# A change to a kernel

A Trainium2 kernel in raw Bass for eight cores. Each change is traced through the code before it is run; then its result is given, and at the end why.

## The inputs

From the reference program:

~~~python
kernel_name = 'mk_seq_preln_d1_jaxref_1024_af4056'
def setup_inputs(seed: int = 0):
    np.random.seed(seed)
    _w = jnp.asarray
    def _L0_attn_setup():
        import jax, jax.numpy as jnp
        import numpy as np
        import math
        HIDDEN = 1024
        HEADS = 16
        HEAD = HIDDEN // HEADS
        B, N = (2, 2048)
        NEG_INF = -10000.0
        key = jax.random.key(seed)
        k1, k2, k3, k4, k5 = jax.random.split(key, 5)
        s = 1.0 / math.sqrt(HIDDEN)
        return {'encodings': jax.random.normal(k1, (B, N, HIDDEN), dtype=jnp.float32), 'attn_w': jax.random.uniform(k2, (3 * HIDDEN, HIDDEN), minval=-s, maxval=s, dtype=jnp.float32), 'attn_b': jax.random.uniform(k3, (3 * HIDDEN,), minval=-s, maxval=s, dtype=jnp.float32), 'out_w': jax.random.uniform(k4, (HIDDEN, HIDDEN), minval=-s, maxval=s, dtype=jnp.float32), 'out_b': jax.random.uniform(k5, (HIDDEN,), minval=-s, maxval=s, dtype=jnp.float32)}
    _L0_attn_in = _L0_attn_setup()
    def _L0_ffn_setup():
        import jax, jax.numpy as jnp
        import numpy as np
        D_MODEL = 1024
        M = 64
        INNER = 16
        key = jax.random.key(seed)
        ks = jax.random.split(key, 9)
        def init(k, shape, fan_in):
            bound = 1.0 / np.sqrt(fan_in)
            return jax.random.uniform(k, shape, jnp.float32, -bound, bound)
        x = jax.random.normal(ks[0], (16, 4096, D_MODEL), dtype=jnp.float32)
        Win = init(ks[1], (D_MODEL, M), D_MODEL)
        bin_ = init(ks[2], (M,), D_MODEL)
        W1 = init(ks[3], (M, INNER), 1)
        b1 = init(ks[4], (M, INNER), 1)
        W2 = init(ks[5], (M, INNER), INNER)
        b2 = init(ks[6], (M,), INNER)
        Wout = init(ks[7], (M, D_MODEL), M)
        bout = init(ks[8], (D_MODEL,), M)
        return {'x': x, 'Win': Win, 'bin_': bin_, 'W1': W1, 'b1': b1, 'W2': W2, 'b2': b2, 'Wout': Wout, 'bout': bout}
    _L0_ffn_in = _L0_ffn_setup()
    _d = {
        "L0_attn_encodings": _L0_attn_in["encodings"],
        "L0_attn_attn_w": _L0_attn_in["attn_w"],
        "L0_attn_attn_b": _L0_attn_in["attn_b"],
        "L0_attn_out_w": _L0_attn_in["out_w"],
        "L0_attn_out_b": _L0_attn_in["out_b"],
        "L0_ffn_Win": _L0_ffn_in["Win"],
        "L0_ffn_bin_": _L0_ffn_in["bin_"],
        "L0_ffn_W1": _L0_ffn_in["W1"],
        "L0_ffn_b1": _L0_ffn_in["b1"],
        "L0_ffn_W2": _L0_ffn_in["W2"],
        "L0_ffn_b2": _L0_ffn_in["b2"],
        "L0_ffn_Wout": _L0_ffn_in["Wout"],
        "L0_ffn_bout": _L0_ffn_in["bout"],
    }
    _x0 = _d["L0_attn_encodings"]
    _d["L0_attn_encodings"] = jax.random.normal(jax.random.fold_in(jax.random.key(seed), 1), (32, 2048, 1024), dtype=_x0.dtype)
    del _x0
    return _d
~~~

## The kernel

This version passes the check below. Parts that the changes do not touch are left out, as marked.

~~~python
import numpy as np
import ml_dtypes
import concourse.bass as bass
import concourse.mybir as mybir
from concourse.bass_utils import run_bass_kernel_spmd
from contextlib import ExitStack
from collections import namedtuple
F32 = mybir.dt.float32
BF16 = mybir.dt.bfloat16
AF = mybir.ActivationFunctionType
ALU = mybir.AluOpType
NSEQ = 4
T = 2048
D = 1024
NH = 16
NP = 8
NG = 4
QB = 512
Step = namedtuple("Step", "kind i a b half")
PSF_KINDS = ("QK", "V", "T1", "T2", "CT", "OP", "SC", "FC", "WO", "BR")
def rounds_of(i):
    nkt = 4 * (i % NG + 1)
    return [(i, u, k0, k0 == 0, k0 + 2 == nkt) for u in range(NP) for k0 in range(0, nkt, 2)]
def tokens(i, nst):
    epi, nx = i - 1, i + 1
    has_n, has_e = nx < nst, 0 <= epi < nst
    C, H = [], []
    def chain(kind, st, a=0, b=0, need=0, side=()):
        C.append((kind, st, a, b, need, list(side)))
    def short(kind, st, a, b, need, side=()):
        H.append((kind, st, a, b, need, list(side)))
    def ls1(t):
        return [("LS", nx, 0, t)] if has_n else []
    def xb(t):
        return [("XB", epi, t, 0)] if has_e else []
    if i == 0:
# ... lines 37 to 44 left out
        lead = len(C)
        C[lead - 8][5].extend(ls1(0) + ls1(1) + [("LR", nx, 0, 0)])
        C[lead - 7][5].extend([("LN", nx, 0, 0)])
        for r in range(2):
            chain("BR", 0, r, 0)
    elif i < nst:
        extra = [ls1(0), ls1(1) + ([("LR", nx, 0, 0)] if has_n else []),
                 xb(0) + ([("LN", nx, 0, 0)] if has_n else []), xb(1)]
        for t in range(4):
            chain("V", i, t, 1, side=extra[t])
        chain("QK", i, 7, 0, side=xb(2))
        chain("QK", i, 7, 1, side=xb(3))
        lead = len(C)
    else:
        lead = 0
    op0 = len(C)
    if has_e:
        for t in range(4):
            for r in range(2):
                chain("OP", epi, t, r)
            C[-1][5].append(("LS", epi, 1, t))
        C[op0 + 3][5].append(("LR", epi, 1, 0))
        C[op0 + 4][5].append(("LN", epi, 1, 0))
        C[op0 + 7][5].append(("LR", epi, 1, 1))
    if has_n:
        for t in range(4):
            for h in range(2):
                side = []
                if h == 1:
                    if t < 2:
                        side.append(("LX", nx, t + 2, 0))
                    elif nx + 1 < nst:
                        side.append(("LX", nx + 1, t - 2, 0))
                    if t == 0:
                        side += [("LN", nx, 0, 1), ("LS", nx, 0, 2)]
                    elif t == 1:
                        side += [("LS", nx, 0, 3), ("LR", nx, 0, 1), ("LN", nx, 0, 2)]
                    elif t == 2:
                        side += [("LN", nx, 0, 3)]
                short("T1", nx, t, h, lead + (2 * t if has_e else 0), side)
    nt1 = len(H)
    if has_n:
        for u in range(3):
            for k in range(2):
                chain("QK", nx, u, k, need=nt1)
    if has_e:
        for t in range(4):
            for h in range(2):
                side = [("LN", epi, 1, t + 1)] if h == 1 and t < 3 else []
                short("T2", epi, t, h, op0 + (6, 7, 9, 10)[t] if has_n else op0 + 8, side)
        chain("SC", epi, need=len(H), side=[("RE", epi, j, 0) for j in range(0 if has_n else 8)])
    v0 = len(C)
    if has_n:
        for t in range(4):
            chain("V", nx, t, 0, need=nt1,
                  side=[("RE", epi, 2 * t + j, 0) for j in range(2)] if has_e else [])
    if has_e:
        chain("FC", epi)
        for t in range(4):
            for r in range(2):
                short("WO", epi, t, r, len(C) + (t if has_n else 0))
    if has_n:
        for u in range(3, 7):
            for k in range(2):
                chain("QK", nx, u, k, need=nt1)
    return C, H
SHORT_NS = {"T1": 240, "T2": 240, "CT": 240, "WO": 216}
CHAIN_NS = 1730
def plan(nst):
    out = []
    def add(kind, i, a=0, b=0, half=-1):
        out.append(Step(kind, i, a, b, half))
    def put(tok, which=None):
        kind, st, a, b, _, side = tok
        if which is None:
            add(kind, st, a, b, 2)
        else:
            add(kind, st, a, b, which)
        if which in (None, 1):
            for k in side:
                add(*k)
    for t in range(4):
        add("LX", 0, t)
    for t in range(4):
# ... lines 129 to 131 left out
        if t == 1:
            add("LN", 0, 0, 0)
    for t in range(4):
        for h in range(2):
            add("T1", 0, t, h, 2)
        if t < 3:
            add("LN", 0, 0, t + 1)
        if t < 2:
            add("LX", 1, t)
    for k in range(2):
        add("QK", 0, 0, k, 2)
    for t in range(4):
        add("V", 0, t, 0, 2)
# ... lines 145 to 147 left out
    for i in range(nst + 1):
        C, H = tokens(i, nst)
        total = len(C) * CHAIN_NS
        rs = rounds_of(i) if i < nst else []
        if i >= 1:
            for t in range(4):
                add("LXR", i - 1, t)
            for t in range(4 if i == nst else 0):
                add("XB", i - 1, t)
        nc_, nh, halfway, spent = 0, 0, False, 0.0
        wts = [1.0 + (0.5 if r[3] else 0.0) for r in rs]
        acc = 0.0
        pend = None
        def take_short():
            nonlocal nh
            if nh < len(H) and H[nh][4] <= nc_:
                put(H[nh])
                nh += 1
                return True
            return False
        def take_half():
            nonlocal nc_, halfway, spent
            if nc_ >= len(C) or C[nc_][4] > nh:
                return False
            put(C[nc_], 1 if halfway else 0)
            spent += CHAIN_NS / 2
            if halfway:
                nc_ += 1
            halfway = not halfway
            return True
        for m, (_, u, k0, first, last) in enumerate(rs):
# ... lines 179 to 182 left out
            if first and (i > 0 or u > 0):
                add("CT", *((i, u - 1) if u else (i - 1, 7)), 0, 2)
            else:
                take_short()
            if first and spent < acc * total - CHAIN_NS / 4:
                take_half()
            add("A", i, n)
            while spent < acc * total - CHAIN_NS / 4:
                if not take_half() and not take_short():
                    break
            n += 1
        if i == nst:
            add("CT", i - 1, 7, 0, 2)
        while nc_ < len(C) or nh < len(H):
            if not take_short():
                assert take_half(), (i, nc_, nh)
        assert not halfway
    return out
class Waiter:
    def __init__(self, engine):
        self.engine = engine
        self.seen = {}
    def wait_ge(self, sem, value):
        if value > self.seen.get(sem.num, 0):
            self.engine.wait_ge(sem, value)
            self.seen[sem.num] = value
def build_program(nseq=NSEQ):
    nc = bass.Bass(target_bir_lowering=False, dynamic_dma_scratch_size=8192)
    def din(name, shape, dt=F32):
        return nc.dram_tensor(name, shape, dt, kind="ExternalInput").ap()
    x_h = din("x", [nseq, T, D])
    out_h = nc.dram_tensor("out", [nseq, T, D], F32, kind="ExternalOutput").ap()
# ... lines 215 to 227 left out
    ident_h = din("ident", [128, 128], BF16)
    tril_h = din("tril", [128, 128], BF16)
    nst = nseq * NG
    steps = plan(nst)
    rounds = [r for i in range(nst) for r in rounds_of(i)]
    with ExitStack() as st:
        def sb(name, shape, dt):
            return st.enter_context(nc.sbuf_tensor(name, shape, dt))
# ... lines 236 to 242 left out
        s_v = sb("s_v", [128, 16 * NH * 65], BF16)
        s_q = sb("s_q", [128, NP * QB], BF16)
        s_xlnT = sb("s_xlnT", [128, 8 * QB], BF16)
        s_ct = [sb(f"s_ct{i}", [128, 8 * QB], BF16) for i in range(2)]
# ... lines 247 to 249 left out
        s_xln = [sb(f"s_xln{i}", [128, 1024], BF16) for i in range(2)]
        s_combn = sb("s_combn", [128, 512], BF16)
# ... lines 252 to 254 left out
        s_id = sb("s_id", [128, 128], BF16)
# ... lines 256 to 263 left out
        s_mv = [sb(f"s_mv{i}", [128, 8], F32) for i in range(2)]
        s_rs = [sb(f"s_rs{i}", [128, 4], F32) for i in range(2)]
        s_rc = sb("s_rc", [128, 8], F32)
        psS = st.enter_context(nc.psum_tensor("psS", [128, 2048], F32))
        psO = st.enter_context(nc.psum_tensor("psO", [128, 1024], F32))
        psF = [st.enter_context(nc.psum_tensor(f"psF{i}", [128, 512], F32)) for i in range(2)]
# ... lines 270 to 283 left out
        def masked_kts(i, k0):
            return [kt for kt in (k0, k0 + 1) if kt >= 4 * (i % NG)]
# ... lines 286 to 289 left out
        def on_act(s):
            return s.kind in ("QK", "V") and s.i % NG in (1, 2) and s.i > 0
        def sem(name):
            return st.enter_context(nc.semaphore(name))
        full = [sem(f"psF{f}_full") for f in range(2)]
        free = [sem(f"psF{f}_free") for f in range(2)]
        scored, expd, masked = sem("scored"), sem("expd"), sem("masked")
        attended, recipd, normed = sem("attended"), sem("recipd"), sem("normed")
# ... lines 298 to 301 left out
        xlnd = [sem(f"xln{k}") for k in range(2)]
        relud, biased = sem("relud"), sem("biased")
        consts, init = sem("consts_in"), sem("init_done")
# ... lines 305 to 312 left out
        def tok0(i):
            return divmod(i, NG)[0], divmod(i, NG)[1] * QB
        def half_cols(buf, h, t):
            return buf[:, 4 * h * QB:4 * (h + 1) * QB].rearrange("p (c t) -> p c t", c=4)[
                :, :, t * 128:(t + 1) * 128]
        def psum_ready(w, key):
            w.wait_ge(full[bank[key]], nth[key] + 1)
        def out_of_psum(w, key):
            w.wait_ge(free[bank[key]], nth[key] + 1)
        def x_source(i, t):
            return (s_xr[t], ld_xr[t], 16) if i == 0 and t >= 2 else (
                s_xl[t % 2], ld_xl[t % 2], 16 * (1 if i == 0 else 2 * i + t // 2))
        def sync(e):
            w = Waiter(e)
            for s in steps:
                i, t = s.i, s.a
                if s.kind == "LX":
                    dst, arrived, _ = x_source(i, t)
                    if i == 1 and t < 2:
                        w.wait_ge(xlnd[0], 2 * t + 2)
                    elif i >= 1:
                        w.wait_ge(xlnd[0], 8 * i + 2 * t - 2 if t >= 2 else 8 * i - 8 + 2 * t + 6)
                    sq, o = tok0(i)
                    e.dma_start(dst[:, :], x_h[sq, o + t * 128:o + (t + 1) * 128, :]).then_inc(arrived, 16)
                elif s.kind == "LXR":
                    if i == 0:
# ... lines 339 to 341 left out
                        else:
                            w.wait_ge(xlnd[0], 2 * t + 2)
# ... lines 344 to 347 left out
                elif s.kind == "WO" and s.b == 1:
# ... lines 349 to 352 left out
            for t in range(4):
                w.wait_ge(stored[t], 16 * nst)
        def tensor(e):
            w = Waiter(e)
            def chain(s, f, lhs, rhs, rows=128):
                for c in range(0 if s.half != 1 else 4, 8 if s.half != 0 else 4):
                    mm = e.matmul(psF[f][0:rows, :], lhs(c), rhs(c), start=c == 0, stop=c == 7,
                                  skip_group_check=True)
                    if c == 7:
                        mm.then_inc(full[f], 1)
            def transposes(f, buf, h):
                pf = psF[f][:, :].bitcast(BF16)
                for c in range(4):
                    cc = 4 * h + c
                    mm = e.transpose(pf[:, c * 128:(c + 1) * 128], buf[:, cc * 128:(cc + 1) * 128], s_id[:, :])
                mm.then_inc(full[f], 1)
            w.wait_ge(consts, 16 * 7)
            for s in steps:
# ... lines 371 to 393 left out
                elif s.kind == "A":
# ... lines 395 to 404 left out
                    for j in range(2):
# ... lines 406 to 412 left out
                        P = s_probs[(a % 2) * 2 + j]
                        for hi in range(2):
                            hh = 2 * u + hi
                            for t in range(m, 4):
                                mm = e.matmul(psO[:, hi * 512 + t * 65:hi * 512 + (t + 1) * 65],
# ... lines 418 to 420 left out
                                              stop=last and j == 1 and t == 3, skip_group_check=True)
                    mm.then_inc(attended, 1)
                elif s.kind == "QK":
                    if i == 0 and s.half != 1:
                        w.wait_ge(ld_wqk[a], 16)
                    for t in range(4):
                        for h in range(2):
                            out_of_psum(w, ("T1", i, t, h))
# ... lines 429 to 431 left out
                elif s.kind == "V":
                    if i == 0 and s.half != 1:
                        w.wait_ge(ld_wv[b], 16)
                    for h in range(2):
                        out_of_psum(w, ("T1", i, a, h))
                    chain(s, f, lambda c: s_xlnT[:, c * QB + a * 128:c * QB + (a + 1) * 128],
                          lambda c: s_wv[:, b * 4096 + c * 512:b * 4096 + (c + 1) * 512])
                elif s.kind == "T1" or s.kind == "T2":
                    k = 0 if s.kind == "T1" else 1
                    w.wait_ge(xlnd[k], 8 * i + 2 * a + b + 1)
                    transposes(f, s_xln[k], b)
                elif s.kind == "CT":
                    w.wait_ge(normed, 2 * (i * NP + a + 1))
                    transposes(f, s_combn, 0)
                elif s.kind == "OP":
                    for u in range(NP):
                        out_of_psum(w, ("CT", i, u, 0))
# ... lines 449 to 451 left out
                elif s.kind == "SC":
                    for t in range(4):
                        for h in range(2):
                            out_of_psum(w, ("T2", i, t, h))
# ... lines 456 to 479 left out
        def evacuate(e, w, s):
            i, a, b = s.i, s.a, s.b
            key = s[:4]
            f = bank[key]
            act = on_act(s)
            if s.kind == "QK":
                dst = (s_k[:, a * T + (i % NG) * QB:a * T + (i % NG + 1) * QB] if b
                       else s_q[:, a * QB:(a + 1) * QB])
                bias = s_bqk[:, a + 8 * b:a + 8 * b + 1]
                w.wait_ge(consts, 16 * 7)
                psum_ready(w, key)
                if act:
                    e.activation(dst, psF[f][:, :], AF.Identity, bias=bias).then_inc(free[f], 1)
                else:
                    e.tensor_scalar(dst, psF[f][:, :], bias, None, ALU.add).then_inc(free[f], 1)
                return
            if s.kind == "V":
                tt = (i % NG) * 4 + a
                dst = s_v[:, (tt * NH + 8 * b) * 65:(tt * NH + 8 * b + 8) * 65].rearrange(
                    "p (h l) -> p h l", l=65)[:, :, 0:64]
                src = psF[f][:, :].rearrange("p (h l) -> p h l", l=64)
            else:
                src = psF[f][:, :].bitcast(BF16)[:, 0:512]
                if s.kind == "CT":
                    dst = s_ct[i % 2][:, a * QB:(a + 1) * QB]
                else:
                    dst = half_cols(s_xlnT if s.kind == "T1" else s_ct[i % 2], b, a)
                    src = src.rearrange("p (c t) -> p c t", c=4)
            psum_ready(w, key)
            if act:
                e.copy(dst, src).then_inc(free[f], 1)
            else:
                e.tensor_copy(dst, src).then_inc(free[f], 1)
        def vector(e):
            w = Waiter(e)
# ... lines 515 to 519 left out
            for s in steps:
                i, a, b = s.i, s.a, s.b
                key = s[:4]
                if s.kind == "A":
# ... lines 524 to 528 left out
                    for hi in range(2):
                        ov = psO[:, hi * 512:hi * 512 + 260].rearrange("p (t l) -> p t l", l=65)
                        e.reciprocal(s_rc[:, hi * 4:hi * 4 + 4].unsqueeze(2), ov[:, :, 64:65]).then_inc(recipd, 1)
                    if unit:
                        psum_ready(w, ("CT", *divmod(unit - 1, NP), 0))
                    for hi in range(2):
                        ov = psO[:, hi * 512:hi * 512 + 260].rearrange("p (t l) -> p t l", l=65)
                        rc = s_rc[:, hi * 4:hi * 4 + 4].unsqueeze(2)
                        dst = s_combn[:, :].rearrange("p (t h l) -> p t h l", t=4, h=2)[:, :, hi, :]
                        w.wait_ge(recipd, 2 * unit + hi + 1)
                        e.tensor_tensor(dst, ov[:, :, 0:64], rc.broadcast_to([128, 4, 64]),
                                        ALU.mult).then_inc(normed, 1)
                elif s.kind == "LS":
                    if a:
# ... lines 543 to 546 left out
                    for h in range(2):
                        if a:
                            out_of_psum(w, ("OP", i, b, h))
                        e.bn_stats(s_st[a][:, b * 12 + h * 6:b * 12 + h * 6 + 6],
                                   src[:, h * 512:(h + 1) * 512]).then_inc(stat[a], 1)
                        nstat[a] += 1
                    w.wait_ge(stat[a], nstat[a])
                    e.bn_aggr(s_mv[a][:, b * 2:b * 2 + 2], s_st[a][:, b * 12:b * 12 + 12]).then_inc(mean[a], 1)
                elif s.kind == "LN":
                    src = s_xr[b] if a else x_source(i, b)[0]
                    w.wait_ge(rstd[a], 2 * i + b // 2 + 1)
                    for h in range(2):
                        if b:
                            psum_ready(w, ("T2" if a else "T1", i, b - 1, h))
                        elif i:
                            psum_ready(w, ("T2" if a else "T1", i - 1, 3, h))
                        e.tensor_scalar(s_xln[a][:, h * 512:(h + 1) * 512], src[:, h * 512:(h + 1) * 512],
                                        s_mv[a][:, b * 2:b * 2 + 1], s_rs[a][:, b:b + 1],
                                        ALU.subtract, ALU.mult).then_inc(xlnd[a], 1)
                elif s.half == 0:
                    continue
                elif s.kind in ("QK", "V", "T1", "T2", "CT"):
                    if not on_act(s):
                        evacuate(e, w, s)
                elif s.kind == "OP" or s.kind == "WO":
                    xr = s_xr[a][:, b * 512:(b + 1) * 512]
                    w.wait_ge(biased, 8 * i + 2 * a + b + 1)
                    psum_ready(w, key)
                    e.tensor_tensor(xr, psF[bank[key]][:, :], xr, ALU.add).then_inc(free[bank[key]], 1)
                elif s.kind == "SC":
                    if i:
                        w.wait_ge(relud, 8 * i)
                    w.wait_ge(consts, 16 * 7)
                    psum_ready(w, key)
                    e.tensor_scalar(s_s[:, :], psF[bank[key]][:, :], s_bin[:, 0:1], None,
                                    ALU.add).then_inc(free[bank[key]], 1)
                elif s.kind == "FC":
                    if i:
# ... lines 585 to 587 left out
                    e.tensor_scalar(s_g[0:64, :], psF[bank[key]][0:64, :], s_b2[:, 0:1], None,
                                    ALU.add).then_inc(free[bank[key]], 1)
                elif s.kind == "BR":
                    psum_ready(w, key)
                    e.tensor_copy(s_ob[:, a * 512:(a + 1) * 512],
                                  psF[bank[key]][:, :]).then_inc(free[bank[key]], 1)
        def scalar(e):
            w = Waiter(e)
            e.dma_start(s_id[:, :], ident_h).then_inc(consts, 16)
            for dst, src in ((s_tril, tril_h), (s_bqk, bqk_h), (s_w1, w1_h), (s_b1, b1_h), (s_bin, bin_h),
                             (s_b2, b2_h)):
                e.dma_start(dst[:, :], src).then_inc(consts, 16)
            for s in steps:
                i, a, b = s.i, s.a, s.b
                if s.kind == "S":
                    _, u, k0, _, _ = rounds[a]
                    for j in range(2):
                        c0 = max(0, k0 + j - 4 * (i % NG)) * 128
                        pv = s_probs[(a % 2) * 2 + j][:, :].rearrange("p (h c) -> p h c", h=2)
                        sv = psS[:, j * 1024:(j + 1) * 1024].rearrange("p (h c) -> p h c", h=2)
                        if a >= 2:
                            w.wait_ge(attended, a - 1)
                        w.wait_ge(scored, 2 * a + j + 1)
                        e.activation(pv[:, :, c0:512], sv[:, :, c0:512], AF.Exp, bias=0.0,
                                     scale=0.125).then_inc(expd, 1)
                elif s.kind == "LR":
                    w.wait_ge(init, 1)
                    w.wait_ge(mean[a], 4 * i + 2 * b + 2)
                    var = s_mv[a][:, b * 4:b * 4 + 4].rearrange("p (j k) -> p j k", k=2)[:, :, 1:2]
                    rs = s_rs[a][:, 2 * b:2 * b + 2]
                    e.activation(rs.unsqueeze(2), var, AF.Ln, bias=s_eps[:, 0:1]).then_inc(lnd[a], 1)
                    w.wait_ge(lnd[a], 2 * i + b + 1)
                    e.activation(rs, rs, AF.Exp, scale=-0.5).then_inc(rstd[a], 1)
                elif s.kind == "RE":
                    out_of_psum(w, ("SC", i, 0, 0))
                    w.wait_ge(consts, 16 * 7)
                    e.activation(s_ct[i % 2][:, a * QB:(a + 1) * QB], s_s[:, :], AF.Relu,
                                 bias=s_b1[:, a:a + 1], scale=s_w1[:, a:a + 1]).then_inc(relud, 1)
                elif s.kind in ("QK", "V", "T1", "T2", "CT") and s.half != 0 and on_act(s):
                    evacuate(e, w, s)
        def gpsimd(e):
            w = Waiter(e)
            def wqk(u):
                e.dma_start(s_wqk[:, u * 2048:(u + 1) * 2048], wqk_h[u]).then_inc(ld_wqk[u], 16)
            def wv(r):
                e.dma_start(s_wv[:, r * 4096:(r + 1) * 4096], wv_h[r]).then_inc(ld_wv[r], 16)
            wqk(0)
            wv(0)
            for u in range(1, 4):
                wqk(u)
            wv(1)
            for u in range(4, 8):
                wqk(u)
            for r in range(2):
                e.dma_start(s_ow[:, r * 4096:(r + 1) * 4096], ow_h[r]).then_inc(ld_ow[r], 16)
            e.dma_start(s_win[:, :].rearrange("p (c f) -> p c f", c=8),
                        win_h.rearrange("(c p) f -> p c f", c=8)).then_inc(ld_ffn, 16)
            e.dma_start(s_fmat[:, :].rearrange("p (c f) -> p c f", c=8),
                        fmat_h.rearrange("(c p) f -> p c f", c=8)).then_inc(ld_ffn, 16)
            e.dma_start(s_wout[:, :], wout_h).then_inc(ld_ffn, 16)
            e.dma_start(bvb[:, 0:8], bv_h).then_inc(ld_row, 16)
            e.dma_start(obr[0:1, 0:1024], ob_h).then_inc(ld_row, 16)
            w.wait_ge(consts, 16 * 7)
            for s in steps:
                i, a, b = s.i, s.a, s.b
                if s.kind == "S":
                    _, u, k0, _, _ = rounds[a]
                    g = i % NG
                    for j in range(2):
                        m = k0 + j - 4 * g
                        if m < 0:
                            continue
                        pv = s_probs[(a % 2) * 2 + j][:, :].rearrange("p (h c) -> p h c", h=2)
                        dg = pv[:, :, m * 128:(m + 1) * 128]
                        tri = s_tril[:, :].unsqueeze(1).broadcast_to([128, 2, 128])
                        w.wait_ge(expd, 2 * a + j + 1)
                        e.tensor_tensor(dg, dg, tri, ALU.mult).then_inc(masked, 1)
                elif s.kind == "XB":
                    for r in range(2):
                        out_of_psum(w, ("BR", 0, r, 0))
                    w.wait_ge(ld_xr[a], 16 * (i + 1 + (a >= 2)))
                    for h in range(2):
                        c = slice(h * 512, (h + 1) * 512)
                        e.tensor_tensor(s_xr[a][:, c], s_xr[a][:, c], s_ob[:, c], ALU.add).then_inc(biased, 1)
# ... lines 672 to 677 left out
def prep_inputs(inputs):
# ... lines 679 to 697 left out
        np.stack([wq, wk], axis=3).transpose(2, 1, 0, 3, 4).reshape(NP, 128, 2048))
    def by_half(w):
        return np.ascontiguousarray(
            w.reshape(8, 128, 2, 512).transpose(2, 1, 0, 3).reshape(2, 128, 4096))
    bqk = np.ascontiguousarray(
        np.concatenate([ab[q_rows].reshape(8, 128), ab[k_rows].reshape(8, 128)], axis=0).T)
    def halves(w):
        return np.ascontiguousarray(
            np.concatenate([w[:, 0::2], w[:, 1::2]], axis=0).astype(np.float32))
# ... lines 707 to 712 left out
    return {
# ... lines 714 to 723 left out
        "ident": np.eye(128, dtype=ml_dtypes.bfloat16),
        "tril": (kk[:, None] <= kk[None, :]).astype(ml_dtypes.bfloat16),
    }
def kernel(**inputs):
    x = np.asarray(inputs["L0_attn_encodings"])
    shared = prep_inputs(inputs)
    nc = build_program(NSEQ)
    in_maps = []
    for core in range(8):
        m = dict(shared)
        m["x"] = np.ascontiguousarray(x[core * NSEQ:(core + 1) * NSEQ])
        in_maps.append(m)
    res = run_bass_kernel_spmd(nc, in_maps, core_ids=list(range(8)))
    return np.concatenate([r["out"] for r in res.results], axis=0)
~~~

## The check

Each version is built for the chip and then run in the instruction-level simulator with its race detector on. The run must end, and the outputs must be finite and agree with the reference within bounds. A version can fail by a data race, a semaphore race, a deadlock, NaN or inf, wrong values, a read of memory that it has not written, or a refusal by the build. The simulator fills memory that was never written with NaN and refuses most reads of bytes that still belong to an earlier tile.

## Change 1, to the kernel above

~~~diff
--- before.py
+++ after.py
@@ -17,7 +17,7 @@
 NG = 4
 QB = 512
 Step = namedtuple("Step", "kind i a b half")
-PSF_KINDS = ("QK", "V", "T1", "T2", "CT", "OP", "SC", "FC", "WO", "BR")
+PSF_KINDS = ("QK", "V", "OP", "SC", "FC", "WO", "BR")
 def rounds_of(i):
     nkt = 4 * (i % NG + 1)
     return [(i, u, k0, k0 == 0, k0 + 2 == nkt) for u in range(NP) for k0 in range(0, nkt, 2)]
@@ -25,14 +25,10 @@
     epi, nx = i - 1, i + 1
     has_n, has_e = nx < nst, 0 <= epi < nst
     C, H = [], []
-    def chain(kind, st, a=0, b=0, need=0, side=()):
-        C.append((kind, st, a, b, need, list(side)))
-    def short(kind, st, a, b, need, side=()):
-        H.append((kind, st, a, b, need, list(side)))
-    def ls1(t):
-        return [("LS", nx, 0, t)] if has_n else []
-    def xb(t):
-        return [("XB", epi, t, 0)] if has_e else []
+    def chain(kind, st, a=0, b=0, side=()):
+        C.append((kind, st, a, b, 0, list(side)))
+    def after(n, *side):
+        C[min(n, len(C) - 1)][5].extend(side)
     if i == 0:
         for u in (1, 2, 3):
             for k in range(2):
@@ -43,17 +39,13 @@
             for k in range(2):
                 chain("QK", 0, u, k)
         lead = len(C)
-        C[lead - 8][5].extend(ls1(0) + ls1(1) + [("LR", nx, 0, 0)])
-        C[lead - 7][5].extend([("LN", nx, 0, 0)])
         for r in range(2):
             chain("BR", 0, r, 0)
     elif i < nst:
-        extra = [ls1(0), ls1(1) + ([("LR", nx, 0, 0)] if has_n else []),
-                 xb(0) + ([("LN", nx, 0, 0)] if has_n else []), xb(1)]
         for t in range(4):
-            chain("V", i, t, 1, side=extra[t])
-        chain("QK", i, 7, 0, side=xb(2))
-        chain("QK", i, 7, 1, side=xb(3))
+            chain("V", i, t, 1)
+        for k in range(2):
+            chain("QK", i, 7, k)
         lead = len(C)
     else:
         lead = 0
@@ -62,65 +54,55 @@
         for t in range(4):
             for r in range(2):
                 chain("OP", epi, t, r)
-            C[-1][5].append(("LS", epi, 1, t))
-        C[op0 + 3][5].append(("LR", epi, 1, 0))
-        C[op0 + 4][5].append(("LN", epi, 1, 0))
-        C[op0 + 7][5].append(("LR", epi, 1, 1))
-    if has_n:
-        for t in range(4):
-            for h in range(2):
-                side = []
-                if h == 1:
-                    if t < 2:
-                        side.append(("LX", nx, t + 2, 0))
-                    elif nx + 1 < nst:
-                        side.append(("LX", nx + 1, t - 2, 0))
-                    if t == 0:
-                        side += [("LN", nx, 0, 1), ("LS", nx, 0, 2)]
-                    elif t == 1:
-                        side += [("LS", nx, 0, 3), ("LR", nx, 0, 1), ("LN", nx, 0, 2)]
-                    elif t == 2:
-                        side += [("LN", nx, 0, 3)]
-                short("T1", nx, t, h, lead + (2 * t if has_e else 0), side)
-    nt1 = len(H)
     if has_n:
         for u in range(3):
             for k in range(2):
-                chain("QK", nx, u, k, need=nt1)
+                chain("QK", nx, u, k)
+    sc = len(C)
     if has_e:
-        for t in range(4):
-            for h in range(2):
-                side = [("LN", epi, 1, t + 1)] if h == 1 and t < 3 else []
-                short("T2", epi, t, h, op0 + (6, 7, 9, 10)[t] if has_n else op0 + 8, side)
-        chain("SC", epi, need=len(H), side=[("RE", epi, j, 0) for j in range(0 if has_n else 8)])
-    v0 = len(C)
+        chain("SC", epi)
     if has_n:
         for t in range(4):
-            chain("V", nx, t, 0, need=nt1,
-                  side=[("RE", epi, 2 * t + j, 0) for j in range(2)] if has_e else [])
+            chain("V", nx, t, 0)
     if has_e:
         chain("FC", epi)
         for t in range(4):
             for r in range(2):
-                short("WO", epi, t, r, len(C) + (t if has_n else 0))
+                H.append(("WO", epi, t, r, len(C) + (t if has_n else 0), []))
     if has_n:
         for u in range(3, 7):
             for k in range(2):
-                chain("QK", nx, u, k, need=nt1)
+                chain("QK", nx, u, k)
+    if has_n:
+        first = lead - 6
+        after(first, ("LS", nx, 0, 0), ("LS", nx, 0, 1), ("LR", nx, 0, 0))
+        after(first + 1, ("LN", nx, 0, 0), ("LX", nx, 2, 0))
+        after(first + 2, ("LN", nx, 0, 1), ("LX", nx, 3, 0))
+        after(lead - 1, ("T1", nx, 0, 0), ("T1", nx, 1, 0), ("LS", nx, 0, 2), ("LS", nx, 0, 3), ("LR", nx, 0, 1))
+        after(lead + 1, ("LN", nx, 0, 2), ("T1", nx, 2, 0))
+        after(lead + 2, ("LN", nx, 0, 3), ("T1", nx, 3, 0))
+        if nx + 1 < nst:
+            after(lead + 4, ("LX", nx + 1, 0, 0), ("LX", nx + 1, 1, 0))
+    if has_e:
+        for t in range(4):
+            after(max(lead - 5, 0) + t, ("XB", epi, t, 0))
+            after(op0 + 2 * t + 1, ("LS", epi, 1, t))
+        after(op0 + 3, ("LR", epi, 1, 0))
+        after(op0 + 4, ("LN", epi, 1, 0), ("T2", epi, 0, 0), ("LN", epi, 1, 1), ("T2", epi, 1, 0))
+        after(op0 + 7, ("LR", epi, 1, 1))
+        after(min(op0 + 8, sc - 1), ("LN", epi, 1, 2), ("T2", epi, 2, 0), ("LN", epi, 1, 3), ("T2", epi, 3, 0))
+        for j in range(8):
+            after(sc + (j // 2 if has_n else 0), ("RE", epi, j, 0))
     return C, H
-SHORT_NS = {"T1": 240, "T2": 240, "CT": 240, "WO": 216}
 CHAIN_NS = 1730
 def plan(nst):
     out = []
-    def add(kind, i, a=0, b=0, half=-1):
+    def add(kind, i, a=0, b=0, half=2):
         out.append(Step(kind, i, a, b, half))
-    def put(tok, which=None):
+    def put(tok, which=2):
         kind, st, a, b, _, side = tok
-        if which is None:
-            add(kind, st, a, b, 2)
-        else:
-            add(kind, st, a, b, which)
-        if which in (None, 1):
+        add(kind, st, a, b, which)
+        if which:
             for k in side:
                 add(*k)
     for t in range(4):
@@ -129,19 +111,15 @@
         add("LS", 0, 0, t)
         if t % 2:
             add("LR", 0, 0, t // 2)
-        if t == 1:
-            add("LN", 0, 0, 0)
+            for q in (t - 1, t):
+                add("LN", 0, 0, q)
+                add("T1", 0, q)
+    for t in range(2):
+        add("LX", 1, t)
+    for k in range(2):
+        add("QK", 0, 0, k)
     for t in range(4):
-        for h in range(2):
-            add("T1", 0, t, h, 2)
-        if t < 3:
-            add("LN", 0, 0, t + 1)
-        if t < 2:
-            add("LX", 1, t)
-    for k in range(2):
-        add("QK", 0, 0, k, 2)
-    for t in range(4):
-        add("V", 0, t, 0, 2)
+        add("V", 0, t, 0)
     flat = [r for i in range(nst) for r in rounds_of(i)]
     add("S", 0, 0)
     n = 0
@@ -152,12 +130,9 @@
         if i >= 1:
             for t in range(4):
                 add("LXR", i - 1, t)
-            for t in range(4 if i == nst else 0):
-                add("XB", i - 1, t)
         nc_, nh, halfway, spent = 0, 0, False, 0.0
         wts = [1.0 + (0.5 if r[3] else 0.0) for r in rs]
         acc = 0.0
-        pend = None
         def take_short():
             nonlocal nh
             if nh < len(H) and H[nh][4] <= nc_:
@@ -167,7 +142,7 @@
             return False
         def take_half():
             nonlocal nc_, halfway, spent
-            if nc_ >= len(C) or C[nc_][4] > nh:
+            if nc_ >= len(C):
                 return False
             put(C[nc_], 1 if halfway else 0)
             spent += CHAIN_NS / 2
@@ -180,22 +155,18 @@
             take_short()
             if n + 1 < len(flat):
                 add("S", flat[n + 1][0], n + 1)
-            if first and (i > 0 or u > 0):
-                add("CT", *((i, u - 1) if u else (i - 1, 7)), 0, 2)
-            else:
-                take_short()
-            if first and spent < acc * total - CHAIN_NS / 4:
+            if spent < acc * total - CHAIN_NS / 4 and first:
                 take_half()
             add("A", i, n)
+            if last:
+                add("CT", i, u)
             while spent < acc * total - CHAIN_NS / 4:
-                if not take_half() and not take_short():
+                if not take_half():
                     break
             n += 1
-        if i == nst:
-            add("CT", i - 1, 7, 0, 2)
         while nc_ < len(C) or nh < len(H):
             if not take_short():
-                assert take_half(), (i, nc_, nh)
+                take_half()
         assert not halfway
     return out
 class Waiter:
@@ -207,7 +178,7 @@
             self.engine.wait_ge(sem, value)
             self.seen[sem.num] = value
 def build_program(nseq=NSEQ):
-    nc = bass.Bass(target_bir_lowering=False, dynamic_dma_scratch_size=8192)
+    nc = bass.Bass(target_bir_lowering=False, dynamic_dma_scratch_size=4096)
     def din(name, shape, dt=F32):
         return nc.dram_tensor(name, shape, dt, kind="ExternalInput").ap()
     x_h = din("x", [nseq, T, D])
@@ -225,7 +196,6 @@
     b2_h = din("b2", [64, 1])
     fmat_h = din("fmat", [D, 64])
     wout_h = din("wout_aug", [65, D])
-    ident_h = din("ident", [128, 128], BF16)
     tril_h = din("tril", [128, 128], BF16)
     nst = nseq * NG
     steps = plan(nst)
@@ -247,12 +217,11 @@
         s_probs = [sb(f"s_probs{i}", [128, 1024], BF16) for i in range(4)]
         s_xl = [sb(f"s_xl{i}", [128, 1024], F32) for i in range(2)]
         s_xr = [sb(f"s_xr{i}", [128, 1024], F32) for i in range(4)]
-        s_xln = [sb(f"s_xln{i}", [128, 1024], BF16) for i in range(2)]
-        s_combn = sb("s_combn", [128, 512], BF16)
+        s_xln = [[sb(f"s_xln{i}{k}", [128, 1024], BF16) for k in range(2)] for i in range(2)]
+        s_combn = [sb(f"s_combn{k}", [128, 512], BF16) for k in range(2)]
         s_g = sb("s_g", [65, 512], BF16)
         s_s = sb("s_s", [128, 512], F32)
         s_ob = sb("s_ob", [128, 1024], BF16)
-        s_id = sb("s_id", [128, 128], BF16)
         s_tril = sb("s_tril", [128, 128], BF16)
         s_bqk = sb("s_bqk", [128, 16], F32)
         s_w1 = sb("s_w1", [128, 8], F32)
@@ -301,6 +270,9 @@
         rstd = [sem(f"rstd{k}") for k in range(2)]
         xlnd = [sem(f"xln{k}") for k in range(2)]
         relud, biased = sem("relud"), sem("biased")
+        xt_in = [sem(f"xlnT_from{k}") for k in range(2)]
+        x2t_in = [sem(f"x2lnT_from{k}") for k in range(2)]
+        ct_in = [sem(f"ct_from{k}") for k in range(2)]
         consts, init = sem("consts_in"), sem("init_done")
         ld_xl = [sem(f"xl{t}_in") for t in range(2)]
         ld_xr = [sem(f"xr{t}_in") for t in range(4)]
@@ -312,9 +284,8 @@
         blk = st.enter_context(nc.Block())
         def tok0(i):
             return divmod(i, NG)[0], divmod(i, NG)[1] * QB
-        def half_cols(buf, h, t):
-            return buf[:, 4 * h * QB:4 * (h + 1) * QB].rearrange("p (c t) -> p c t", c=4)[
-                :, :, t * 128:(t + 1) * 128]
+        def token_cols(buf, t):
+            return buf[:, :].rearrange("p (c t) -> p c t", c=8)[:, :, t * 128:(t + 1) * 128]
         def psum_ready(w, key):
             w.wait_ge(full[bank[key]], nth[key] + 1)
         def out_of_psum(w, key):
@@ -329,9 +300,9 @@
                 if s.kind == "LX":
                     dst, arrived, _ = x_source(i, t)
                     if i == 1 and t < 2:
-                        w.wait_ge(xlnd[0], 2 * t + 2)
+                        w.wait_ge(xlnd[0], t + 1)
                     elif i >= 1:
-                        w.wait_ge(xlnd[0], 8 * i + 2 * t - 2 if t >= 2 else 8 * i - 8 + 2 * t + 6)
+                        w.wait_ge(xlnd[0], 4 * i + t - 1)
                     sq, o = tok0(i)
                     e.dma_start(dst[:, :], x_h[sq, o + t * 128:o + (t + 1) * 128, :]).then_inc(arrived, 16)
                 elif s.kind == "LXR":
@@ -340,11 +311,33 @@
                             for r in range(2):
                                 psum_ready(w, ("BR", 0, r, 0))
                         else:
-                            w.wait_ge(xlnd[0], 2 * t + 2)
+                            w.wait_ge(xlnd[0], t + 1)
                     else:
                         w.wait_ge(stored[t], 16 * i)
                     sq, o = tok0(i)
                     e.dma_start(s_xr[t][:, :], x_h[sq, o + t * 128:o + (t + 1) * 128, :]).then_inc(ld_xr[t], 16)
+                elif s.kind == "T1":
+                    w.wait_ge(xlnd[0], 4 * i + t + 1)
+                    if i:
+                        for q in range(4):
+                            psum_ready(w, ("V", i - 1, q, 1))
+                        for k in range(2):
+                            psum_ready(w, ("QK", i - 1, 7, k))
+                    e.dma_start_transpose(token_cols(s_xlnT, t), s_xln[0][t % 2][:, :]).then_inc(xt_in[t % 2], 16)
+                elif s.kind == "T2":
+                    w.wait_ge(xlnd[1], 4 * i + t + 1)
+                    for r in range(2):
+                        psum_ready(w, ("OP", i, t, r))
+                    e.dma_start_transpose(token_cols(s_ct[i % 2], t),
+                                          s_xln[1][t % 2][:, :]).then_inc(x2t_in[t % 2], 16)
+                elif s.kind == "CT":
+                    unit = i * NP + t
+                    w.wait_ge(normed, 2 * (unit + 1))
+                    if i >= 2:
+                        psum_ready(w, ("FC", i - 2, 0, 0))
+                    e.dma_start_transpose(
+                        s_ct[i % 2][:, t * QB:(t + 1) * QB].rearrange("p (t k) -> p t k", t=4),
+                        s_combn[unit % 2][:, :]).then_inc(ct_in[unit % 2], 16)
                 elif s.kind == "WO" and s.b == 1:
                     out_of_psum(w, ("WO", i, t, 0))
                     out_of_psum(w, ("WO", i, t, 1))
@@ -360,13 +353,6 @@
                                   skip_group_check=True)
                     if c == 7:
                         mm.then_inc(full[f], 1)
-            def transposes(f, buf, h):
-                pf = psF[f][:, :].bitcast(BF16)
-                for c in range(4):
-                    cc = 4 * h + c
-                    mm = e.transpose(pf[:, c * 128:(c + 1) * 128], buf[:, cc * 128:(cc + 1) * 128], s_id[:, :])
-                mm.then_inc(full[f], 1)
-            w.wait_ge(consts, 16 * 7)
             for s in steps:
                 i, a, b = s.i, s.a, s.b
                 if s.kind in PSF_KINDS:
@@ -423,36 +409,26 @@
                 elif s.kind == "QK":
                     if i == 0 and s.half != 1:
                         w.wait_ge(ld_wqk[a], 16)
-                    for t in range(4):
-                        for h in range(2):
-                            out_of_psum(w, ("T1", i, t, h))
+                    for k in range(2):
+                        w.wait_ge(xt_in[k], 32 * (i + 1))
                     o = a * 2048 + b * 128
                     chain(s, f, lambda c: s_wqk[:, o + c * 256:o + c * 256 + 128],
                           lambda c: s_xlnT[:, c * QB:(c + 1) * QB])
                 elif s.kind == "V":
                     if i == 0 and s.half != 1:
                         w.wait_ge(ld_wv[b], 16)
-                    for h in range(2):
-                        out_of_psum(w, ("T1", i, a, h))
+                    w.wait_ge(xt_in[a % 2], 32 * i + 16 * (a // 2 + 1))
                     chain(s, f, lambda c: s_xlnT[:, c * QB + a * 128:c * QB + (a + 1) * 128],
                           lambda c: s_wv[:, b * 4096 + c * 512:b * 4096 + (c + 1) * 512])
-                elif s.kind == "T1" or s.kind == "T2":
-                    k = 0 if s.kind == "T1" else 1
-                    w.wait_ge(xlnd[k], 8 * i + 2 * a + b + 1)
-                    transposes(f, s_xln[k], b)
-                elif s.kind == "CT":
-                    w.wait_ge(normed, 2 * (i * NP + a + 1))
-                    transposes(f, s_combn, 0)
                 elif s.kind == "OP":
-                    for u in range(NP):
-                        out_of_psum(w, ("CT", i, u, 0))
+                    for k in range(2):
+                        w.wait_ge(ct_in[k], 64 * (i + 1))
                     ct = s_ct[i % 2]
                     chain(s, f, lambda c: ct[:, c * QB + a * 128:c * QB + (a + 1) * 128],
                           lambda c: s_ow[:, b * 4096 + c * 512:b * 4096 + (c + 1) * 512])
                 elif s.kind == "SC":
-                    for t in range(4):
-                        for h in range(2):
-                            out_of_psum(w, ("T2", i, t, h))
+                    for k in range(2):
+                        w.wait_ge(x2t_in[k], 32 * (i + 1))
                     w.wait_ge(ld_ffn, 48)
                     ct = s_ct[i % 2]
                     chain(s, f, lambda c: s_win[:, c * 128:(c + 1) * 128],
@@ -486,25 +462,17 @@
                 dst = (s_k[:, a * T + (i % NG) * QB:a * T + (i % NG + 1) * QB] if b
                        else s_q[:, a * QB:(a + 1) * QB])
                 bias = s_bqk[:, a + 8 * b:a + 8 * b + 1]
-                w.wait_ge(consts, 16 * 7)
+                w.wait_ge(consts, 16 * 6)
                 psum_ready(w, key)
                 if act:
                     e.activation(dst, psF[f][:, :], AF.Identity, bias=bias).then_inc(free[f], 1)
                 else:
                     e.tensor_scalar(dst, psF[f][:, :], bias, None, ALU.add).then_inc(free[f], 1)
                 return
-            if s.kind == "V":
-                tt = (i % NG) * 4 + a
-                dst = s_v[:, (tt * NH + 8 * b) * 65:(tt * NH + 8 * b + 8) * 65].rearrange(
-                    "p (h l) -> p h l", l=65)[:, :, 0:64]
-                src = psF[f][:, :].rearrange("p (h l) -> p h l", l=64)
-            else:
-                src = psF[f][:, :].bitcast(BF16)[:, 0:512]
-                if s.kind == "CT":
-                    dst = s_ct[i % 2][:, a * QB:(a + 1) * QB]
-                else:
-                    dst = half_cols(s_xlnT if s.kind == "T1" else s_ct[i % 2], b, a)
-                    src = src.rearrange("p (c t) -> p c t", c=4)
+            tt = (i % NG) * 4 + a
+            dst = s_v[:, (tt * NH + 8 * b) * 65:(tt * NH + 8 * b + 8) * 65].rearrange(
+                "p (h l) -> p h l", l=65)[:, :, 0:64]
+            src = psF[f][:, :].rearrange("p (h l) -> p h l", l=64)
             psum_ready(w, key)
             if act:
                 e.copy(dst, src).then_inc(free[f], 1)
@@ -529,12 +497,12 @@
                     for hi in range(2):
                         ov = psO[:, hi * 512:hi * 512 + 260].rearrange("p (t l) -> p t l", l=65)
                         e.reciprocal(s_rc[:, hi * 4:hi * 4 + 4].unsqueeze(2), ov[:, :, 64:65]).then_inc(recipd, 1)
-                    if unit:
-                        psum_ready(w, ("CT", *divmod(unit - 1, NP), 0))
+                    if unit >= 2:
+                        w.wait_ge(ct_in[unit % 2], 16 * (unit // 2))
                     for hi in range(2):
                         ov = psO[:, hi * 512:hi * 512 + 260].rearrange("p (t l) -> p t l", l=65)
                         rc = s_rc[:, hi * 4:hi * 4 + 4].unsqueeze(2)
-                        dst = s_combn[:, :].rearrange("p (t h l) -> p t h l", t=4, h=2)[:, :, hi, :]
+                        dst = s_combn[unit % 2][:, :].rearrange("p (t h l) -> p t h l", t=4, h=2)[:, :, hi, :]
                         w.wait_ge(recipd, 2 * unit + hi + 1)
                         e.tensor_tensor(dst, ov[:, :, 0:64], rc.broadcast_to([128, 4, 64]),
                                         ALU.mult).then_inc(normed, 1)
@@ -555,17 +523,18 @@
                 elif s.kind == "LN":
                     src = s_xr[b] if a else x_source(i, b)[0]
                     w.wait_ge(rstd[a], 2 * i + b // 2 + 1)
+                    done = x2t_in[b % 2] if a else xt_in[b % 2]
+                    if i or b >= 2:
+                        w.wait_ge(done, 32 * i + 16 * (b // 2))
                     for h in range(2):
-                        if b:
-                            psum_ready(w, ("T2" if a else "T1", i, b - 1, h))
-                        elif i:
-                            psum_ready(w, ("T2" if a else "T1", i - 1, 3, h))
-                        e.tensor_scalar(s_xln[a][:, h * 512:(h + 1) * 512], src[:, h * 512:(h + 1) * 512],
-                                        s_mv[a][:, b * 2:b * 2 + 1], s_rs[a][:, b:b + 1],
-                                        ALU.subtract, ALU.mult).then_inc(xlnd[a], 1)
+                        norm = e.tensor_scalar(s_xln[a][b % 2][:, h * 512:(h + 1) * 512],
+                                               src[:, h * 512:(h + 1) * 512],
+                                               s_mv[a][:, b * 2:b * 2 + 1], s_rs[a][:, b:b + 1],
+                                               ALU.subtract, ALU.mult)
+                    norm.then_inc(xlnd[a], 1)
                 elif s.half == 0:
                     continue
-                elif s.kind in ("QK", "V", "T1", "T2", "CT"):
+                elif s.kind in ("QK", "V"):
                     if not on_act(s):
                         evacuate(e, w, s)
                 elif s.kind == "OP" or s.kind == "WO":
@@ -576,7 +545,7 @@
                 elif s.kind == "SC":
                     if i:
                         w.wait_ge(relud, 8 * i)
-                    w.wait_ge(consts, 16 * 7)
+                    w.wait_ge(consts, 16 * 6)
                     psum_ready(w, key)
                     e.tensor_scalar(s_s[:, :], psF[bank[key]][:, :], s_bin[:, 0:1], None,
                                     ALU.add).then_inc(free[bank[key]], 1)
@@ -593,7 +562,6 @@
                                   psF[bank[key]][:, :]).then_inc(free[bank[key]], 1)
         def scalar(e):
             w = Waiter(e)
-            e.dma_start(s_id[:, :], ident_h).then_inc(consts, 16)
             for dst, src in ((s_tril, tril_h), (s_bqk, bqk_h), (s_w1, w1_h), (s_b1, b1_h), (s_bin, bin_h),
                              (s_b2, b2_h)):
                 e.dma_start(dst[:, :], src).then_inc(consts, 16)
@@ -620,10 +588,10 @@
                     e.activation(rs, rs, AF.Exp, scale=-0.5).then_inc(rstd[a], 1)
                 elif s.kind == "RE":
                     out_of_psum(w, ("SC", i, 0, 0))
-                    w.wait_ge(consts, 16 * 7)
+                    w.wait_ge(consts, 16 * 6)
                     e.activation(s_ct[i % 2][:, a * QB:(a + 1) * QB], s_s[:, :], AF.Relu,
                                  bias=s_b1[:, a:a + 1], scale=s_w1[:, a:a + 1]).then_inc(relud, 1)
-                elif s.kind in ("QK", "V", "T1", "T2", "CT") and s.half != 0 and on_act(s):
+                elif s.kind in ("QK", "V") and s.half != 0 and on_act(s):
                     evacuate(e, w, s)
         def gpsimd(e):
             w = Waiter(e)
@@ -647,7 +615,7 @@
             e.dma_start(s_wout[:, :], wout_h).then_inc(ld_ffn, 16)
             e.dma_start(bvb[:, 0:8], bv_h).then_inc(ld_row, 16)
             e.dma_start(obr[0:1, 0:1024], ob_h).then_inc(ld_row, 16)
-            w.wait_ge(consts, 16 * 7)
+            w.wait_ge(consts, 16 * 6)
             for s in steps:
                 i, a, b = s.i, s.a, s.b
                 if s.kind == "S":
@@ -721,7 +689,6 @@
         "b2": np.ascontiguousarray(b2.reshape(64, 1)),
         "fmat": fmat.reshape(D, 64),
         "wout_aug": np.ascontiguousarray(np.concatenate([wout, bout.reshape(1, D)], axis=0)),
-        "ident": np.eye(128, dtype=ml_dtypes.bfloat16),
         "tril": (kk[:, None] <= kk[None, :]).astype(ml_dtypes.bfloat16),
     }
 def kernel(**inputs):
~~~

### Trace

1. Hunks in order.
- `PSF_KINDS` loses T1, T2, CT, so banks psF0/psF1 carry only matmul results.
- `tokens` is rewritten: LN, T1, T2, LX, XB, RE become side tokens placed by `after`; only WO stays in `H`.
- `plan`: T1 and T2 are one step per tile; CT follows the last A of a unit.
- Scratch goes from 8192 to 4096; `s_id` and its input go; `s_xln` and `s_combn` become pairs.
- New semaphores `xt_in`, `x2t_in`, `ct_in`.
- Sync issues the DMA transposes; tensor, vector, scalar and gpsimd waits follow; `consts` totals 96.
- Partly left out: plan, prep_inputs, sync, tensor, tokens, vector.

2. Constants. Scalar now issues six DMAs (tril, bqk, w1, b1, bin, b2), so `16 * 6` is reached. The shown waits in evacuate, SC, RE and gpsimd all say 6. The PE's opening wait goes with its only shown need, `s_id`. Closed.

3. Space. Growth is 4096 (xln) + 1024 (combn) - 256 (id) = 4864 bytes per partition, against 4096 released from the scratch: net 768. Growth is small; several allocations are left out.

4. Transpose legality. The operands are bf16, 128 partitions, SBUF destination, issued from SP. The Trainium skill allows the plain DMA transpose on HWDGE with 2-byte data and 32-byte alignment; `token_cols` starts at t*256 bytes. For T1, [128,1024] goes to [128, 8, 128] with block step QB, element (p,c,t) from (t, c*128+p), the layout of the old PE copies. CT goes to [128,4,128], one block per 128 queries, also as before. Every transpose is on sync, so two streams never overlap, the corruption case the skill warns of.

5. Are the DMA counts unambiguous? `xt_in[0]` serves t=0 and t=2. LN(i,2) waits `32*i + 16`, so T1(i,0) has landed before xln[0][0] is rewritten, and T1(i,2) waits on that LN. LN(i+1,0) waits 32*(i+1), after T1(i,2). `x2t_in` has the same form. For `ct_in`, unit 2 waits 16, unit 3 waits 16 on the other, unit 127 waits 16*63; each is the previous use of its slot. No two DMAs on one of these semaphores are in flight together.

6. LN increments only through `norm`, the second half. Does xlnd cover the first half's write? VectorE is strict FIFO and, per the skill, the next op starts after the drain; this is a cross-engine completion signal, not a same-engine read. LR already leans on the same order: it rewrites `s_rs` after `mean`, which follows the LN reads without an xlnd wait on vector. Closed.

7. LX counts, one per tile now. LX(1,0) waits 1 and LX(1,1) waits 2. LX(i,2) waits 4i+1, which is LN(i,0); LX(i,3) waits 4i+2. LX(i,0) waits 4i-1, which is LN(i-1,2), and LX(i,1) waits 4i. LXR(0,2) waits 3, the reader LN(0,2) of `s_xr[2]`. All match.

8. Overwrites by the DMAs. T1(i) waits V(i-1,q,1) and QK(i-1,7,k), the last readers of xlnT, and PE matmuls complete in order. T2(i,t) waits OP(i,t,0..1), whose lhs is exactly token columns t. CT(i) waits FC(i-2), the last reader of that `s_ct`; RE writes follow SC's evacuation. Readers: OP waits 64 on each `ct_in` per stage (4 units per parity), SC 32 and QK 32 per parity, V its own tile. Closed.

9. Can a wait point later in the plan? Stage i >= 1: T1(nx,3) sits after lead+2 while QK(nx,0,0) is lead+8. Fine. Stage 0 has no OP: BR takes lead and lead+1, so QK(1,0,0) is lead+2, and T1(1,3) comes after that very chain. PE blocks at half 0 on `xt_in[1]` = 64. Does the producer depend on that PE step?

10. QK(1) is `on_act`, so vector does not evacuate it. LN(1,3) needs rstd from LR(1,0,1), emitted at lead-1, and T1(1,1), also at lead-1. Sync's T1(1,3) needs only stage 0 chains and that LN. The remaining danger is a last A, or its CT, between the two halves: vector or sync would then wait for the blocked PE.

11. With lead 18 (6 QK, 4 V, 8 QK, as the token structure suggests) C has 38 chains, 76 halves; weights sum to 20. After u=3 the target is 37.5, so 38 halves are placed. In u=4's first round the target is 43.2: half 38 goes before A, then 39 to 43 in one while loop. QK(1,0,0) is halves 40 and 41, adjacent, with no A between them. LN(1,3) and T1(1,3) follow at once, so vector and sync reach them and PE is released. The acc update is a left-out line; this arithmetic assumes equal accumulation by weight.

12. Last stage, i = nst: lead = 0, so XB(epi,0) comes after OP chain 0, whose evacuation waits `biased`. gpsimd's XB waits only on BR and on `ld_xr`, loaded by LXR at the stage start; nothing there waits on OP. T2(2) and T2(3) land at min(8, 7) after LR, before SC. Closed.

13. Shorts between halves: WO is at most one per loop turn, with a half of a chain nearly every turn. In stage 15, WO needs all 16 chains taken, so none is open. In stages 1 to 14 the final drain finds all halves placed (67 is below 67.5). The bank assignment is left out.

14. RE order: in the middle stages j//2 puts them after SC and three V chains, before FC at sc+5; in the last all eight follow SC. XB at lead-5+t (1 to 4) precedes OP at 6.

15. One removal remains: PE formerly waited `normed` through CT before the next unit's first A, which also protected psO. Whether A waits on `normed` itself is in left-out lines, so it cannot be settled here and supplies no fault.

16. Forecast: no printed line yields a failure. The riskiest new access is PE's early wait for T1(1,3) in stage 0; it is closed by `on_act` and by the adjacent halves. The psO wait and the left-out allocations are the residual risks. A pass is expected.

Verdict before the run: it passes the check (chance of passing: 77 in 100).

### Result

The version passed the check.

## Why change 1 passed

A near version failed with a data race:

~~~text
RaceCondition: Single-core race (core 0)
READ(s_xr0) without proper synchronization with prior op WRITE(s_xr0) which is DVE instruction #1601, but this READ is only synchronized with DVE instructions through #1600.
Prior Instruction I-26851 : DVE TensorTensor out=[dt.float32@s_xr0_set:[[1024, 128], [1, 512]]] in=[dt.float32@psF0_set:[[512, 128], [1, 512]], dt.float32@s_xr0_set:[[1024, 128], [1, 512]]] op=AluOpType.add  update:S[psF0_free]++1
Current Instruction I-28170 :  PL TensorTensor out=[dt.float32@s_xr0_set:[[1024, 128], [1, 512]]] in=[dt.float32@s_xr0_set:[[1024, 128], [1, 512]], dt.bfloat16@s_ob_set:[[1024, 128], [1, 512]]] op=AluOpType.add  update:S[biased]++1
~~~

From that version to this one:

~~~diff
--- before.py
+++ after.py
@@ -131,6 +131,4 @@
             for t in range(4):
                 add("LXR", i - 1, t)
-            for t in range(4 if i == nst else 0):
-                add("XB", i - 1, t)
         nc_, nh, halfway, spent = 0, 0, False, 0.0
         wts = [1.0 + (0.5 if r[3] else 0.0) for r in rs]
~~~

The near version broke at the bias `s_ob` on `s_xr`, which `XB` must add once per tile. In the passing kernel before the change, `xb` sides existed only in the `elif i < nst` branch, so plan's `for t in range(4 if i == nst else 0)` supplied the last stage. The new `tokens` emits `("XB", epi, t, 0)` under `if has_e`, which includes `i == nst`, and the change deletes plan's loop. Each tile keeps one `XB`.

The near version kept both. Likely the pair is this: plan's `XB(15,0)` raises `biased`, so vector's `OP(15,0,0)` passes its wait for 121 and adds psF0 into `s_xr[0]` (I-26851). The second `XB`, a side of chain 0, waits only for `BR` and `ld_xr`, both already met, then Pool reads `s_xr0` (I-28170, `biased`). Nothing orders Pool after that DVE add; the message says the read is synchronized only through DVE #1600.

With one `XB`, Pool's add comes first: `OP` waits on `biased`, which only that add supplies. The deciding rule comes from the code and the message: `biased` orders OP after XB, never XB after OP.

On a chip. No chip run of this version is shown, and a pass in the simulator leaves that open.

The trace in hindsight. The forecast was right, but the trace never noted the deletion of plan's last-stage `XB` loop, nor that each `XB` must occur once. Step 12 came nearest, placing the last stage's `XB` and its waits correctly.

Step 6 is false where it says "per the skill, the next op starts after the drain": the VectorE page adds that a next op that is not held starts earlier, and that DRAIN is no data-visibility fence. The pass settles this only for the checker.

Step 11 (chain order and `acc`), step 13's bank assignment and step 15 rested on left-out lines. The pass settles the open doubt on space, and in the simulator the one on `psO`.

To carry over. When a step's emission moves from a special-case loop into a general token list, count its emissions in the first, middle and last stages, because a semaphore that orders its consumer after it does not order a duplicate after that consumer.
